# A change to a kernel

A Trainium2 kernel in raw Bass. Each change is traced through the code before it is run; then its result is given, and at the end why.

## The inputs

From the reference program:

~~~python
kernel_name = 'mk_conv_preact_d4_conv_nchw128_r2_f963cf'
~~~

The reference program's inputs, by name, type and shape:

~~~text
x: float32 [16, 64, 64, 64]
L0_conv_experts: float32 [4, 64, 64, 3, 3]
L0_conv_bias: float32 [4, 64]
L0_conv_w1: float32 [32, 64]
L0_conv_b1: float32 [32]
L0_conv_w2: float32 [4, 32]
L0_conv_b2: float32 [4]
L1_conv_w_d: float32 [64, 64, 9]
L1_conv_b_d: float32 [64]
L1_conv_w_u: float32 [64, 64, 9]
L1_conv_b_u: float32 [64]
L1_conv_w_r: float32 [64, 64, 9]
L1_conv_b_r: float32 [64]
L1_conv_w_l: float32 [64, 64, 9]
L1_conv_b_l: float32 [64]
L2_conv_qk_w: float32 [128, 64]
L2_conv_qk_b: float32 [128]
L2_conv_lepe_w: float32 [64, 1, 3, 3]
L2_conv_lepe_b: float32 [64]
L3_conv_w_d: float32 [64, 64, 9]
L3_conv_b_d: float32 [64]
L3_conv_w_u: float32 [64, 64, 9]
L3_conv_b_u: float32 [64]
L3_conv_w_r: float32 [64, 64, 9]
L3_conv_b_r: float32 [64]
L3_conv_w_l: float32 [64, 64, 9]
L3_conv_b_l: float32 [64]
~~~

## The kernel

This version passes the check below. Parts that the changes do not touch are left out, as marked.

~~~python
from contextlib import ExitStack
import concourse.bass as bass
from concourse import mybir
P = 128
B, C, H, W = 16, 64, 64, 64
HALF = 64
J = 32
GROUPS = 32
KTAPS = 9
NBLK = 5
NB = B // 2
PADJ = 2
STEPS = 63
F32 = mybir.dt.float32
F32R = mybir.dt.float32r
I32 = mybir.dt.int32
ALU = mybir.AluOpType
ACT = mybir.ActivationFunctionType
AX_X = mybir.AxisListType.X
def semaphores(nc, ctx, tag):
    taken = []
    def sem(name):
        taken.append(nc.alloc_semaphore(name=f"{tag}_{name}"))
        return taken[-1]
    def clear():
        nc.clear_and_free_semaphores(taken)
        nc.all_engine_barrier()
    ctx.callback(clear)
    return sem
def sweep_pair(nc, ctx, S, base, w_taps, biases, tag):
    def sb(name, shape, dt=F32):
        return ctx.enter_context(nc.sbuf_tensor(f"{tag}_{name}", shape, dt))
    sem = semaphores(nc, ctx, tag)
    w_raw = sb("w_raw", [P, 2, NBLK * P])
    w_hi = sb("w_hi", [P, 2, NBLK * P], F32R)
    w_lo = sb("w_lo", [P, 2, NBLK * P], F32R)
    bias = sb("bias", [P, 2])
    neg_bias = sb("neg_bias", [P, 2])
    row_b = [sb(f"row_b{p}", [P, J, NB]) for p in range(2)]
    x_hi = [sb(f"x_hi{p}", [P, J + 2 * PADJ, NB], F32R) for p in range(2)]
    x_lo = [sb(f"x_lo{p}", [P, J + 2 * PADJ, NB], F32R) for p in range(2)]
    conv = [ctx.enter_context(nc.psum_tensor(f"{tag}_conv{p}", [P, 512], F32)) for p in range(2)]
    w_zeroed = sem("w_zeroed")
    w_loaded = sem("w_loaded")
    b_loaded = sem("b_loaded")
    b_ready = sem("b_ready")
    w_hi_ready = sem("w_hi_ready")
    w_ready = sem("w_ready")
    pads_ready = sem("pads_ready")
    row_b_ready = [sem(f"row_b_ready{p}") for p in range(2)]
    conv_done = [sem(f"conv_done{p}") for p in range(2)]
    new_ready = [sem(f"new_ready{p}") for p in range(2)]
    hi_ready = [sem(f"hi_ready{p}") for p in range(2)]
    lo_ready = [sem(f"lo_ready{p}") for p in range(2)]
    def slots(p):
        return slice(base + p * NB, base + (p + 1) * NB)
    def turned(ap):
        return ap.rearrange("p j b -> p b j")
    def inner(tile):
        return turned(tile[:, PADJ:PADJ + J, :])
    def row_of(p, row):
        return S[:, slots(p), row, :]
    def sums(p):
        return turned(conv[p][:, 0:NB * J].rearrange("p (j b) -> p j b", b=NB))
    def biased(p):
        return turned(row_b[p][:, :, :])
    with nc.Block() as block:
        @block.sync
        def _(sp):
            sp.wait_ge(w_zeroed, 1)
            for k in range(2):
                blocks = w_raw[:, k, :].rearrange("p (s o c) -> p s o c", s=NBLK, o=2)
                for pi in range(2):
                    for po in range(2):
                        s0 = 1 if pi < po else 0
                        s1 = NBLK - 1 if pi > po else NBLK
                        t0 = 2 * s0 + pi - po
                        sp.dma_start(blocks[pi * HALF:(pi + 1) * HALF, s0:s1, po, :],
                                     w_taps[k][:, t0:t0 + 2 * (s1 - s0) - 1:2, :]).then_inc(w_loaded, 16)
        @block.gpsimd
        def _(pool):
            for k in range(2):
                for half in range(2):
                    pool.dma_start(bias[half * HALF:(half + 1) * HALF, k:k + 1],
                                   biases[k].rearrange("(c a) -> c a", a=1)).then_inc(b_loaded, 16)
        @block.scalar
        def _(act):
            act.wait_ge(b_loaded, 64)
            for k in range(2):
                with act.Fori(0, STEPS) as i:
                    row = act.snap(i + 1 if k == 0 else i * -1 + (STEPS - 1))
                    step = act.snap(i + (k * STEPS + 1))
                    for p in range(2):
                        act.wait_ge(hi_ready[p], step)
                        nc.scalar.activation(biased(p), row_of(p, bass.ds(row, 1)),
                                             ACT.Identity, bias=bias[:, k:k + 1]).then_inc(row_b_ready[p], 1)
        @block.vector
        def _(dve):
            nc.vector.memset(w_raw[:, :, :], 0.0).then_inc(w_zeroed, 1)
            for p in range(2):
                nc.vector.memset(x_hi[p][:, :, :].bitcast(F32), 0.0).then_inc(pads_ready, 1)
                nc.vector.memset(x_lo[p][:, :, :].bitcast(F32), 0.0).then_inc(pads_ready, 1)
            dve.wait_ge(b_loaded, 64)
            nc.vector.tensor_scalar_mul(neg_bias[:, :], bias[:, :], -1.0).then_inc(b_ready, 1)
            dve.wait_ge(pads_ready, 4)
            for p in range(2):
                nc.vector.tensor_copy(inner(x_hi[p]), row_of(p, 0)).then_inc(hi_ready[p], 1)
                dve.wait_ge(hi_ready[p], 1)
                nc.vector.tensor_tensor(inner(x_lo[p]), row_of(p, 0), inner(x_hi[p]).bitcast(F32), ALU.subtract).then_inc(lo_ready[p], 1)
            dve.wait_ge(w_loaded, 8 * 16)
            nc.vector.tensor_copy(w_hi[:, :, :], w_raw[:, :, :]).then_inc(w_hi_ready, 1)
            dve.wait_ge(w_hi_ready, 1)
            nc.vector.tensor_tensor(w_lo[:, :, :], w_raw[:, :, :], w_hi[:, :, :].bitcast(F32),
                                    ALU.subtract).then_inc(w_ready, 1)
            dve.wait_ge(b_ready, 1)
            for k in range(2):
                with dve.Fori(0, STEPS) as i:
                    row = dve.snap(i + 1 if k == 0 else i * -1 + (STEPS - 1))
                    step = dve.snap(i + (k * STEPS + 1))
                    for p in range(2):
                        new = row_of(p, bass.ds(row, 1))
                        dve.wait_ge(row_b_ready[p], step)
                        dve.wait_ge(conv_done[p], step)
                        nc.vector.scalar_tensor_tensor(
                            out=new, in0=sums(p), scalar=neg_bias[:, k:k + 1], in1=biased(p),
                            op0=ALU.max, op1=ALU.add).then_inc(new_ready[p], 1)
                        dve.wait_ge(new_ready[p], step)
                        nc.vector.tensor_scalar(inner(x_hi[p]), new, 1.0, None, ALU.mult).then_inc(hi_ready[p], 1)
                        dve.wait_ge(hi_ready[p], step + 1)
                        nc.vector.tensor_tensor(inner(x_lo[p]), new, inner(x_hi[p]).bitcast(F32), ALU.subtract).then_inc(lo_ready[p], 1)
        @block.tensor
        def _(pe):
            pe.wait_ge(w_ready, 1)
            for k in range(2):
                with pe.Fori(0, STEPS) as i:
                    step = pe.snap(i + (k * STEPS + 1))
                    for p in range(2):
                        out = conv[p][:, 0:NB * J]
                        pe.wait_ge(hi_ready[p], step)
                        for s in range(NBLK):
                            for n, w in enumerate((w_hi, w_lo)):
                                nc.tensor.matmul(out, w[:, k, s * P:(s + 1) * P], x_hi[p][:, s:s + J, :],
                                                 start=(s == 0 and n == 0), stop=False)
                        pe.wait_ge(lo_ready[p], step)
                        for s in range(NBLK):
                            mm = nc.tensor.matmul(out, w_hi[:, k, s * P:(s + 1) * P], x_lo[p][:, s:s + J, :],
                                                  start=False, stop=(s == NBLK - 1))
                        mm.then_inc(conv_done[p], 1)
def relayout(nc, ctx, S, tag):
    MOVES = [[(0, 0, 0, J), (1, 0, 0, J), (0, 1, 0, J // 2)], [(0, 1, J // 2, J), (1, 1, 0, J)]]
    sem = semaphores(nc, ctx, tag)
    moved = [sem(f"moved_{e}") for e in ("dve", "act")]
    def quarter(b, pw, ph, h0, h1):
        src = S[pw * HALF:(pw + 1) * HALF, bass.ds(b + 1, 1), :, :].rearrange("p a (h q) w -> p (a q) h w", q=2)[:, ph, h0:h1]
        dst = S[ph * HALF:(ph + 1) * HALF, bass.ds(b, 1), :, :].rearrange("p a (w q) h -> p (a q) h w", q=2)[:, pw, h0:h1]
        return dst, src
    with nc.Block() as block:
        @block.vector
        def _(dve):
            with dve.Fori(0, B) as b:
                for move in MOVES[0]:
                    nc.vector.tensor_copy(*quarter(b, *move)).then_inc(moved[0], 1)
                for m, moves in zip(moved, MOVES):
                    dve.wait_ge(m, b * len(moves) + len(moves))
        @block.scalar
        def _(act):
            with act.Fori(0, B) as b:
                for move in MOVES[1]:
                    nc.scalar.copy(*quarter(b, *move)).then_inc(moved[1], 1)
                for m, moves in zip(moved, MOVES):
                    act.wait_ge(m, b * len(moves) + len(moves))
def wait_from(eng, sem, value):
    if not isinstance(value, int) or value > 0:
        eng.wait_ge(sem, value)
CH = 4
CB = J // CH
WP = W + 2
KE = 4
HID = 32
PER_LOOP = 29
NORM_OPS = [4, 7, 10, 14]
PER = 4
TURNS = 3
GN_EPS = 1e-5
class Chain:
    def __init__(self, eng, sem):
        self.eng, self.sem, self.count, self.offset = eng, sem, 0, 0
    def step(self, instruction):
        instruction.then_inc(self.sem, 1)
        self.count += 1
        self.eng.wait_ge(self.sem, self.offset + self.count)
    def carry(self, pause):
        self.eng.tensor_tensor(pause, pause, pause, ALU.mult).then_inc(self.sem, 1)
        self.count += 1
    def mark(self, instruction):
        instruction.then_inc(self.sem, 1)
        self.count += 1
        return self.count
    def wait_for(self, mark):
        self.eng.wait_ge(self.sem, self.offset + mark)
    def turn(self, t, per_turn):
        self.offset, self.per_turn, self.start = t * per_turn, per_turn, self.count
    def leave(self, turns):
        assert self.count - self.start == self.per_turn, self.count - self.start
        self.count += (turns - 1) * self.per_turn
        self.offset = 0
NEWTON_STEPS = 11
def newton_rsqrt(eng, chain, out, guess, half_var, one_half, tmp, ready):
    for i in range(3):
        chain.step(eng.tensor_tensor(tmp, guess, guess, ALU.mult))
        chain.step(eng.tensor_tensor(tmp, tmp, half_var, ALU.mult))
        chain.step(eng.tensor_tensor(tmp, one_half, tmp, ALU.subtract))
        if i < 2:
            chain.step(eng.tensor_tensor(guess, guess, tmp, ALU.mult))
    eng.tensor_tensor(out, guess, tmp, ALU.mult).then_inc(ready, 1)
def rsqrt_guess(nc, chain, guess, half, var):
    chain.step(nc.vector.tensor_scalar(half.bitcast(I32), var.bitcast(I32), 1, None, ALU.logical_shift_right))
    chain.step(nc.vector.tensor_scalar(var, var, 0.5, None, ALU.mult))
    return nc.vector.tensor_scalar(guess.bitcast(I32), half.bitcast(I32), -1.0, float(0x5f3759df), ALU.mult, ALU.add)
def dyn_conv(nc, ctx, S, x_in, x1_out, experts, bias_k, w1, b1, w2, b2, group_avg):
    def sb(name, shape, dt=F32):
        return ctx.enter_context(nc.sbuf_tensor(f"dc_{name}", shape, dt))
    sem = semaphores(nc, ctx, "dc")
    raw = [sb(f"raw{u}", [P, J, W]) for u in range(PER)]
    xn = S[:, 0, :, :].rearrange("p a b -> p (a b)").rearrange("p (u m i w) -> p u m i w", u=2, m=2, i=CB)
    xz_hi = [sb(f"xz_hi{u}", [P, 2, CB, WP], F32R) for u in range(2)]
    xz_lo = [sb(f"xz_lo{u}", [P, 2, CB, WP], F32R) for u in range(2)]
    ex = sb("ex", [P, KE, 2 * 3, P])
    w_mix = sb("w_mix", [P, 2 * 3, P])
    w_hi = sb("w_hi", [P, 2 * 3, P], F32R)
    w_lo = sb("w_lo", [P, 2 * 3, P], F32R)
    avg = sb("avg", [P, P])
    ones = sb("ones", [HID, P])
    w1s = sb("w1s", [P, HID])
    zeros = sb("zeros", [P, W])
    bn = sb("bn", [P, 2, CH, 6])
    small = sb("small", [P, 72])
    pause = small[:, 70:71]
    b1s, h, w2s, w2h = small[0:HID, 0:1], small[0:HID, 1:2], small[0:HID, 4:8], small[0:HID, 8:12]
    b2s, bks = small[:, 12:16], small[:, 16:20]
    logit, prob, alpha, bprod = small[:, 20:24], small[:, 24:28], small[:, 28:32], small[:, 32:36]
    top, total, beff, gmean = small[:, 36:37], small[:, 37:38], small[:, 38:39], small[:, 39:40]
    stat = [small[:, 40 + 4 * i:44 + 4 * i].rearrange("p (a b) -> p a b", a=2) for i in range(3)]
    mv, me, gs = stat
    sq = small[:, 52:54]
    var = small[:, 54:56]
    guess, sq_pool, three_halves = small[:, 64:66], small[:, 66:68], small[:, 68:70]
    affine = [small[:, 56 + 4 * u:60 + 4 * u].rearrange("p (b a) -> p b a", b=2) for u in range(2)]
    conv = [ctx.enter_context(nc.psum_tensor(f"dc_conv{u}", [P, 512], F32)) for u in range(2)]
    tiny = ctx.enter_context(nc.psum_tensor("dc_tiny", [P, 512], F32))
    hid_ps, logit_ps = tiny[0:HID, 8:9], tiny[:, 16:16 + KE]
    group_ps = tiny[:, 0:4].rearrange("p (a b) -> p a b", a=2)
    consts_in, ex_zeroed, ex_in, set_up = sem("consts_in"), sem("ex_zeroed"), sem("ex_in"), sem("set_up")
    raw_in = [sem(f"raw_in{u}") for u in range(PER)]
    x1_stored, s_done = sem("x1_stored"), sem("s_done")
    xn_ready, hi_ready, lo_ready = sem("xn_ready"), sem("hi_ready"), sem("lo_ready")
    conv_done, evac_done, w_ready = sem("conv_done"), sem("evac_done"), sem("w_ready")
    me_ready, group_done, var_ready = sem("me_ready"), sem("group_done"), sem("var_ready")
    rstd_ready, affine_ready, gmean_ready = sem("rstd_ready"), sem("affine_ready"), sem("gmean_ready")
    hid_done, h_ready, w2h_ready = sem("hid_done"), sem("h_ready"), sem("w2h_ready")
    logit_done, logit_ready, prob_ready = sem("logit_done"), sem("logit_ready"), sem("prob_ready")
    dve_step, pool_step = sem("dve_step"), sem("pool_step")
    RES, INP, BOTH = slice(0, 1), slice(1, 2), slice(0, 2)
    def chunk(t, q):
        return t[:, q * CB:(q + 1) * CB, :].rearrange("p i w -> p (i w)")
    def slot_move(n, u, parity, ph, pw):
        part = slice(ph * HALF, (ph + 1) * HALF)
        dst = S[pw * HALF:(pw + 1) * HALF, bass.ds(n + 1, 1), :, :].rearrange("p a (h q) w -> p (a q) h w", q=2)[:, ph]
        src = raw[u][part, :, :].rearrange("p i (w q) -> p q i w", q=2)[:, pw]
        return dst, src, affine[parity][part, 0, RES], affine[parity][part, 1, RES]
    def cols(n):
        return INP if isinstance(n, int) and n == 0 else RES if isinstance(n, int) and n == B - 1 else BOTH
    def walk(eng, sample, chain=None, per_turn=0):
        sample(0, 0)
        sample(0, 1)
        with eng.Fori(0, TURNS) as t:
            if chain:
                chain.turn(t, per_turn)
            for k in range(2, 2 + PER):
                sample(t, k)
        if chain:
            chain.leave(TURNS)
        sample(TURNS, 2)
        sample(TURNS, 3)
    with nc.Block() as block:
        @block.sync
        def _(sp):
            def load(n, u):
                for half in range(2):
                    sp.dma_start(raw[u][half * HALF:(half + 1) * HALF, :, :],
                                 x_in[bass.ds(n, 1), :, :, half, :].rearrange("a c i w -> (a c) i w")
                                 ).then_inc(raw_in[u], 16)
            def store(n, u):
                sp.wait_ge(evac_done, n * CH + CH)
                sp.dma_start(x1_out[bass.ds(n, 1), :, :].rearrange("a p f -> (a p) f"),
                             raw[u][:, :, :].rearrange("p i w -> p (i w)")).then_inc(x1_stored, 16)
            for n in range(PER):
                load(n, n)
            with sp.Fori(0, B // PER - 1) as t:
                for u in range(PER):
                    n = t * PER + u
                    store(n, u)
                    sp.wait_ge(x1_stored, n * 16 + 16)
                    sp.wait_ge(s_done, n * 4 + 4)
                    load(n + PER, u)
            for n in range(B - PER, B):
                store(n, n % PER)
            sp.wait_ge(x1_stored, 16 * B)
        @block.gpsimd
        def _(pool):
            pool.dma_start(avg[:, :], group_avg).then_inc(consts_in, 16)
            for half in range(2):
                pool.dma_start(w1s[half * HALF:(half + 1) * HALF, :], w1).then_inc(consts_in, 16)
                pool.dma_start(bks[half * HALF:(half + 1) * HALF, :], bias_k).then_inc(consts_in, 16)
            pool.dma_start(b1s, b1.rearrange("(c a) -> c a", a=1)).then_inc(consts_in, 16)
            pool.dma_start(w2s, w2).then_inc(consts_in, 16)
            pool.dma_start(b2s, b2.rearrange("(a k) -> a k", a=1).to_broadcast([P, KE])).then_inc(consts_in, 16)
            chain = Chain(pool, pool_step)
            def rstd(r, parity, c):
                pool.wait_ge(var_ready, r + 1)
                newton_rsqrt(nc.gpsimd, chain, affine[parity][:, 0, c], guess[:, c], var[:, c], three_halves[:, c], sq_pool[:, c], rstd_ready)
            def low(n, q):
                u = q % 2
                pool.wait_ge(hi_ready, n * CH + (q + 1))
                nc.gpsimd.tensor_tensor(xz_lo[u][:, :, :, 1:W + 1], xn[:, u, :, :, :],
                                        xz_hi[u][:, :, :, 1:W + 1].bitcast(F32), ALU.subtract).then_inc(lo_ready, 1)
            def sample(t, k):
                n = t * PER + k
                low(n, 0)
                low(n, 1)
                rstd(n + 1, k % 2, cols(n))
                low(n, 2)
                low(n, 3)
            pool.wait_ge(set_up, 7)
            rstd(0, 1, INP)
            walk(pool, sample, chain, PER * NEWTON_STEPS)
            rstd(B + 1, 0, RES)
        @block.scalar
        def _(act):
            act.wait_ge(ex_zeroed, 1)
            for m, pi, po, kh in ((0, 0, 0, 1), (0, 0, 1, 0), (0, 1, 0, 2), (0, 1, 1, 1), (1, 0, 1, 2), (1, 1, 0, 0)):
                for k in range(KE):
                    act.dma_start(ex[pi * HALF:(pi + 1) * HALF, k, 3 * m:3 * m + 3, po * C:(po + 1) * C],
                                   experts[:, k, kh, :, :]).then_inc(ex_in, 16)
            def normalise(t, k, q):
                n, u, x = t * PER + k, q % 2, raw[k % PER]
                scale, shift = affine[(k + 1) % 2][:, 0, INP], affine[(k + 1) % 2][:, 1, INP]
                ev, od = slice(0, HALF), slice(HALF, P)
                act.wait_ge(affine_ready, n + 1)
                wait_from(act, lo_ready, n * CH + (q - 1))
                parts = [(slice(0, P), 0, 0, q * CB, CB), (ev, 1, 0, q * CB + 1, CB), (od, 1, 0, q * CB - 1, CB)]
                if q == 0:
                    parts[2] = (od, 1, 1, 0, CB - 1)
                    nc.scalar.activation(xn[od, u, 1, 0, :], zeros[od, :], ACT.Identity).then_inc(xn_ready, 1)
                if q == CH - 1:
                    parts[1] = (ev, 1, 0, q * CB + 1, CB - 1)
                    nc.scalar.activation(xn[ev, u, 1, CB - 1, :], zeros[ev, :], ACT.Identity).then_inc(xn_ready, 1)
                for part, m, to, at, rows in parts:
                    nc.scalar.activation(xn[part, u, m, to:to + rows, :], x[part, at:at + rows, :], ACT.Identity,
                                         bias=shift[part, :], scale=scale[part, :]).then_inc(xn_ready, 1)
            def hidden(m):
                act.wait_ge(hid_done, m + 1)
                nc.scalar.activation(h, hid_ps, ACT.Relu, bias=b1s, scale=0.5).then_inc(h_ready, 1)
            def exps(m):
                act.wait_ge(logit_ready, m + 1)
                nc.scalar.activation(prob, logit, ACT.Exp, accum_out=total).then_inc(prob_ready, 1)
            def to_slot(n, u, parity, round_):
                act.wait_ge(affine_ready, round_ + 1)
                for pw in range(2):
                    dst, src, scale, shift = slot_move(n, u, parity, 1, pw)
                    nc.scalar.activation(dst, src, ACT.Identity, bias=shift, scale=scale).then_inc(s_done, 1)
            def sample(t, k):
                n = t * PER + k
                first, last = isinstance(n, int) and n == 0, isinstance(n, int) and n == B - 1
                normalise(t, k, 1)
                normalise(t, k, 2)
                normalise(t, k, 3)
                if not last:
                    hidden(n + 1)
                if not first:
                    to_slot(n - 1, (k - 1) % PER, k % 2, n + 1)
                if not last:
                    normalise(t, k + 1, 0)
                    exps(n + 1)
            act.wait_ge(set_up, 7)
            act.wait_ge(consts_in, 8 * 16)
            hidden(0)
            normalise(0, 0, 0)
            exps(0)
            walk(act, sample)
            to_slot(B - 1, (B - 1) % PER, 0, B + 1)
        @block.tensor
        def _(pe):
            def group(r, c):
                pe.wait_ge(me_ready, r + 1)
                nc.tensor.matmul(group_ps[:, c, :], avg[:, :], me[:, c, :], start=True, stop=True).then_inc(group_done, 1)
            def hid(m):
                pe.wait_ge(gmean_ready, m + 1)
                nc.tensor.matmul(hid_ps, w1s[:, :], gmean, start=True, stop=True).then_inc(hid_done, 1)
            def logits(m):
                pe.wait_ge(w2h_ready, m + 1)
                nc.tensor.matmul(logit_ps, ones[:, :], w2h, start=True, stop=True).then_inc(logit_done, 1)
            def products_high(n, q, m):
                g, u = n * CH + q, q % 2
                if m == 0:
                    pe.wait_ge(hi_ready, g + 1)
                    wait_from(pe, evac_done, g - 1)
                    if q == 0:
                        pe.wait_ge(w_ready, n + 1)
                for dw in range(3):
                    for j, w in enumerate((w_hi, w_lo)):
                        nc.tensor.matmul(conv[u][:, :], w[:, 3 * m + dw, :], xz_hi[u][:, m, :, dw:dw + W],
                                         start=(m == dw == j == 0), stop=False)
            def products_low(n, q):
                g, u = n * CH + q, q % 2
                pe.wait_ge(lo_ready, g + 1)
                for m in range(2):
                    for dw in range(3):
                        mm = nc.tensor.matmul(conv[u][:, :], w_hi[:, 3 * m + dw, :], xz_lo[u][:, m, :, dw:dw + W],
                                              start=False, stop=(m == 1 and dw == 2))
                mm.then_inc(conv_done, 1)
            def sample(t, k):
                n = t * PER + k
                last = isinstance(n, int) and n == B - 1
                products_high(n, 0, 0)
                products_high(n, 0, 1)
                products_low(n, 0)
                group(n + 1, cols(n))
                products_high(n, 1, 0)
                products_high(n, 1, 1)
                products_low(n, 1)
                products_high(n, 2, 0)
                if not last:
                    hid(n + 1)
                products_high(n, 2, 1)
                products_low(n, 2)
                if not last:
                    logits(n + 1)
                products_high(n, 3, 0)
                products_high(n, 3, 1)
                products_low(n, 3)
            pe.wait_ge(consts_in, 8 * 16)
            pe.wait_ge(set_up, 7)
            group(0, INP)
            hid(0)
            logits(0)
            walk(pe, sample)
            group(B + 1, RES)
        @block.vector
        def _(dve):
            chain = Chain(dve, dve_step)
            marks = {}
            def input_stats(t, k, q):
                if q == 0:
                    dve.wait_ge(raw_in[k % PER], t * 32 + 32 * (k // PER + 1))
                marks["input"] = chain.mark(nc.vector.bn_stats(bn[:, 1, q, :], chunk(raw[k % PER], q)))
            def aggregate(kind, which):
                chain.wait_for(marks[kind])
                chain.carry(pause)
                chain.step(nc.vector.bn_aggr(mv[:, which, :], bn[:, which, :, :]))
            def squares(c):
                chain.step(nc.vector.tensor_tensor(sq[:, c], mv[:, c, 0], mv[:, c, 0], ALU.mult))
                nc.vector.tensor_copy(me[:, c, 0], mv[:, c, 0])
                nc.vector.tensor_tensor(me[:, c, 1], sq[:, c], mv[:, c, 1], ALU.add).then_inc(me_ready, 1)
            def group_var(r, c):
                dve.wait_ge(group_done, r + 1)
                chain.step(nc.vector.tensor_copy(gs[:, c, :], group_ps[:, c, :]))
                chain.step(nc.vector.tensor_tensor(sq[:, c], gs[:, c, 0], gs[:, c, 0], ALU.mult))
                chain.step(nc.vector.scalar_tensor_tensor(out=var[:, c], in0=gs[:, c, 1], scalar=GN_EPS, in1=sq[:, c],
                                                          op0=ALU.add, op1=ALU.subtract))
                rsqrt_guess(nc, chain, guess[:, c], sq[:, c], var[:, c]).then_inc(var_ready, 1)
            def group_affine(r, parity, c):
                dve.wait_ge(rstd_ready, r + 1)
                nc.vector.scalar_tensor_tensor(out=affine[parity][:, 1, c], in0=gs[:, c, 0], scalar=-1.0,
                                               in1=affine[parity][:, 0, c], op0=ALU.mult,
                                               op1=ALU.mult).then_inc(affine_ready, 1)
                dve.wait_ge(affine_ready, r + 1)
            def gate_mean(parity):
                nc.vector.tensor_scalar(gmean, mv[:, INP, 0], affine[parity][:, 0, INP], affine[parity][:, 1, INP],
                                        ALU.mult, ALU.add).then_inc(gmean_ready, 1)
            def to_slot(n, u, parity):
                for pw in range(2):
                    dst, src, scale, shift = slot_move(n, u, parity, 0, pw)
                    nc.vector.tensor_scalar(dst, src, scale, shift, ALU.mult, ALU.add).then_inc(s_done, 1)
            def gate_hidden(m):
                dve.wait_ge(h_ready, m + 1)
                nc.vector.tensor_scalar(w2h, w2s, h, None, ALU.mult).then_inc(w2h_ready, 1)
            def softmax_in(m):
                dve.wait_ge(logit_done, m + 1)
                chain.step(nc.vector.tensor_tensor(logit, logit_ps, b2s, ALU.add))
                chain.step(nc.vector.reduce_max(top, logit, AX_X))
                nc.vector.tensor_scalar(logit, logit, top, None, ALU.subtract).then_inc(logit_ready, 1)
            def mixing_weights(m):
                dve.wait_ge(prob_ready, m + 1)
                chain.step(nc.vector.reciprocal(total, total))
                chain.step(nc.vector.tensor_scalar(alpha, prob, total, None, ALU.mult))
            def mix(m, k):
                if k == 0:
                    added = nc.vector.tensor_scalar(w_mix[:, :, :], ex[:, 0, :, :], alpha[:, 0:1], None, ALU.mult)
                else:
                    chain.wait_for(marks["mix"])
                    added = nc.vector.scalar_tensor_tensor(out=w_mix[:, :, :], in0=ex[:, k, :, :], scalar=alpha[:, k:k + 1],
                                                           in1=w_mix[:, :, :], op0=ALU.mult, op1=ALU.add)
                marks["mix"] = chain.mark(added)
            def split_weights(m):
                wait_from(dve, conv_done, m * CH)
                chain.wait_for(marks["mix"])
                chain.step(nc.vector.tensor_copy(w_hi[:, :, :], w_mix[:, :, :]))
                nc.vector.tensor_tensor(w_lo[:, :, :], w_mix[:, :, :], w_hi[:, :, :].bitcast(F32),
                                        ALU.subtract).then_inc(w_ready, 1)
            def split_chunk(n, q):
                g, u = n * CH + q, q % 2
                dve.wait_ge(xn_ready, n * NORM_OPS[-1] + NORM_OPS[q])
                wait_from(dve, conv_done, g - 1)
                nc.vector.tensor_copy(xz_hi[u][:, :, :, 1:W + 1], xn[:, u, :, :, :]).then_inc(hi_ready, 1)
            def residual(g, u_raw, q):
                dve.wait_ge(conv_done, g + 1)
                x = chunk(raw[u_raw], q)
                nc.vector.scalar_tensor_tensor(out=x, in0=conv[q % 2][:, :], scalar=beff, in1=x,
                                               op0=ALU.add, op1=ALU.add).then_inc(evac_done, 1)
                dve.wait_ge(evac_done, g + 1)
                marks["result"] = chain.mark(nc.vector.bn_stats(bn[:, 0, q, :], x))
            def effective_bias():
                chain.step(nc.vector.tensor_tensor(bprod, bks, alpha, ALU.mult))
                chain.step(nc.vector.reduce_sum(beff, bprod, AX_X))
# ... lines 526 to 596 left out
HEADS, HD = 8, 8
QR = 8
AT_LOOP = 42
PE_TAPS = [(1, 1), (0, 1), (2, 1), (0, 0)]
DVE_TAPS = [(1, 0), (1, 2), (0, 2), (2, 0), (2, 2)]
def attention(nc, ctx, S, x1, x2, x3, consts, cos_k, sin_k, cos_q, sin_q, wqk, bqk, lepe_w, lepe_b):
    def sb(name, shape, dt=F32):
        return ctx.enter_context(nc.sbuf_tensor(f"at_{name}", shape, dt))
    sem = semaphores(nc, ctx, "at")
    xr = sb("xr", [P, J, W])
    G = sb("G", [P, J, W])
    T = sb("T", [P, J + 2, C])
# ... lines 609 to 639 left out
    bank = lambda name: ctx.enter_context(nc.psum_tensor(f"at_ps_{name}", [P, 512], F32))
# ... lines 641 to 658 left out
    RES, INP = 0, 1
    lo, hi = slice(0, HALF), slice(HALF, P)
    def walk(eng, sample, chain=None, per_turn=0):
        sample(0)
        with eng.Fori(0, B - 2) as t:
# ... lines 664 to 669 left out
    def pairs(ap):
        return ap.rearrange("p i (k e) -> p i k e", e=2)
    def table(which, b):
        return tab_k[:, which, b * 8:(b + 1) * 8, :].unsqueeze(3).to_broadcast([P, 8, J, 2])
    def angle(which, c):
        return tab_q[:, which, c * QR:(c + 1) * QR].unsqueeze(2).to_broadcast([P, QR, C])
    def bank_rows(ps):
        return ps[:, :].rearrange("p (h c) -> p h c", h=QR)
    def res_rows(c):
        return res[:, :, c * QR:(c + 1) * QR].rearrange("p c h -> p h c")
    def tap_views(t, c, out):
        kh, kw = t
        c0, c1 = (1 if kh == 0 else 0), (C - 1 if kh == 2 else C)
        return out[:, :, c0:c1], T[:, kw + c * QR:kw + (c + 1) * QR, c0 + kh - 1:c1 + kh - 1]
    def slot_move(m, g, pw):
        part = slice(g * HALF, (g + 1) * HALF)
        dst = S[pw * HALF:(pw + 1) * HALF, bass.ds(m * -1 + B, 1), :, g * 16:(g + 1) * 16].rearrange("p a h w -> p (a h) w")
        src = res[part, :, :].rearrange("p c (w q) -> p q c w", q=2)[:, pw]
        return dst, src, affine[part, 0, RES:RES + 1], affine[part, 1, RES:RES + 1]
    first = lambda m: isinstance(m, int) and m == 0
    last = lambda m: isinstance(m, int) and m == B - 1
    with nc.Block() as block:
        @block.sync
        def _(sp):
            def load_x1(m):
                sp.dma_start(xr[:, :, :].rearrange("p i w -> p (i w)"),
                             x1[bass.ds(m * -1 + (B - 1), 1), :, :].rearrange("a p f -> (a p) f")).then_inc(x1_in, 16)
            def halves(ap, m):
                return [ap[bass.ds(m * -1 + (B - 1), 1)].rearrange("a c h w -> (a c) h w")[:, :, g * J:(g + 1) * J] for g in range(2)]
            def store_x2(m):
                sp.wait_ge(x2_ready, m + 1)
                for half in range(2):
                    sp.dma_start(x2[bass.ds(m * -1 + (B - 1), 1)].rearrange("a c (i q) w -> (a c) q i w", q=2)[:, half],
                                 xr[half * HALF:(half + 1) * HALF, :, :]).then_inc(x2_stored, 16)
            load_x1(0)
            store_x2(0)
            def sample(m):
                before, after = m * 32, m + 1
                if not isinstance(m, int):
                    m = sp.snap(m)
                    before, after = sp.snap(m * 32), sp.snap(m + 1)
                if not last(m):
                    sp.wait_ge(g_ready, after)
                sp.wait_ge(x2_stored, before + 32)
                if not last(m):
                    load_x1(m + 1)
                if not first(m):
                    for q in range(2):
                        sp.wait_ge(x3_stored[q], before)
                    sp.wait_ge(s_done, before)
                for g, src in enumerate(halves(x2, m)):
                    sp.dma_start(res[g * HALF:(g + 1) * HALF, :, :], src).then_inc(res_in, 16)
                if not last(m):
                    store_x2(m + 1)
                sp.wait_ge(out_added, m * 4 + 4)
                for g in range(2):
                    for q in range(2):
                        dst = x3[bass.ds(m * -1 + (B - 1), 1), q * HALF:(q + 1) * HALF, :].rearrange(
                            "a p (i w) -> (a p) i w", i=J)[:, :, g * J:(g + 1) * J]
                        src = res[g * HALF:(g + 1) * HALF, :, :].rearrange("p (i q) w -> p q i w", q=2)[:, q]
                        sp.dma_start(dst, src).then_inc(x3_stored[q], 16)
            walk(sp, sample)
            for q in range(2):
                sp.wait_ge(x3_stored[q], 32 * B)
        @block.gpsimd
        def _(pool):
# ... lines 736 to 750 left out
            def rstd(kind, r):
                pool.wait_ge(var_ready[kind], r + 1)
                c = slice(kind, kind + 1)
                newton_rsqrt(nc.gpsimd, chain, affine[:, 0, c], guess[:, c], var[:, c], three_halves[:, c], sq_pool[:, c], rstd_ready[kind])
            def to_result(m, c):
                if c == 0:
                    pool.wait_ge(res_in, m * 32 + 32)
                pool.wait_ge(lepe_ready, m * 4 + (c + 1))
                nc.gpsimd.tensor_tensor(res_rows(c), res_rows(c), lepe[c % 2], ALU.add).then_inc(out_added, 1)
            pool.wait_ge(consts_in, 16 * 16)
            pool.wait_ge(set_up, 6)
# ... lines 762 to 771 left out
            def q_sin(m, c):
                g = m * 4 + c
                pool.wait_ge(qz_ready, g + 1)
                wait_from(pool, out_done, g)
                nc.gpsimd.tensor_tensor(qs[:, :, :], qe[c % 2][:, :, :], angle(1, c), ALU.mult).then_inc(qs_ready, 1)
# ... lines 777 to 797 left out
            def normalise(m):
                act.wait_ge(affine_ready[INP], m + 1)
                wait_from(act, kv_done, m * 4)
                nc.scalar.activation(G[:, :, :].rearrange("p (i g) w -> p g i w", g=2),
                                     xr[:, :, :].rearrange("p (g i) w -> p g i w", g=2), ACT.Identity, bias=affine[:, 1, INP:INP + 1],
                                     scale=affine[:, 0, INP:INP + 1]).then_inc(g_ready, 1)
# ... lines 804 to 814 left out
            def expand(m, c):
                g = m * 4 + c
                act.wait_ge(rz_ready, g + 1)
                wait_from(act, out_done, g)
                nc.scalar.activation(rzx[:, :, :].rearrange("p (t h) (k e) -> p t h k e", h=2, e=HD),
                                     rz[:, :, :].rearrange("p t (h k) -> p t h k", h=2).unsqueeze(4).to_broadcast([P, 4, 2, HEADS, HD]),
                                     ACT.Identity).then_inc(rzx_ready, 1)
            def first_tap(m, c):
                if c == 0:
                    act.wait_ge(kv_done, m * 4 + 4)
                wait_from(act, out_added, m * 4 + (c - 1))
                t = DVE_TAPS[0]
                out, x = tap_views(t, c, lepe[c % 2])
                w = lw[:, 3 * t[0] + t[1]:3 * t[0] + t[1] + 1]
                nc.scalar.activation(out, x, ACT.Identity, bias=lb, scale=w).then_inc(lepe_begun, 1)
            def copy_turned(m, b):
                if b == 0:
                    wait_from(act, q_done, m * 4)
                    wait_from(act, lepe_done, m * 4)
                    wait_from(act, taps_done, m * 4)
                act.wait_ge(tr_done, m * 4 + (b + 1))
                nc.scalar.copy(T[:, 1 + 8 * b:9 + 8 * b, :], bank_rows(tk_ps[b % 2])).then_inc(t_ready, 1)
            def edges(m):
                act.wait_ge(t_ready, m * 6 + 4)
                nc.scalar.copy(T[hi, 0, :], T[lo, J, :]).then_inc(t_ready, 1)
                nc.scalar.copy(T[lo, J + 1, :], T[hi, 1, :]).then_inc(t_ready, 1)
            def k_exp(m, b):
                g = m * 4 + b
                act.wait_ge(kt_ready, g + 1)
                wait_from(act, kk_ready, g - 1)
                nc.scalar.activation(ke[b % 2][:, :, :], kt[b % 2][:, :, :], ACT.Exp).then_inc(ke_ready, 1)
                act.wait_ge(ke_ready, g + 1)
                nc.scalar.activation(kt[b % 2][:, :, :], kt[b % 2][:, :, :], ACT.Relu).then_inc(kr_ready, 1)
            def to_slot(m):
                act.wait_ge(affine_ready[RES], m + 1)
                for pw in range(2):
                    dst, src, scale, shift = slot_move(m, 1, pw)
                    nc.scalar.activation(dst, src, ACT.Identity, bias=shift, scale=scale).then_inc(s_done, 8)
# ... lines 853 to 885 left out
            def group(kind, r):
                pe.wait_ge(me_ready[kind], r + 1)
                nc.tensor.matmul(group_ps[:, kind, :], avg, me[:, kind, :], start=True, stop=True).then_inc(group_done[kind], 1)
# ... lines 889 to 899 left out
            def q_chunk(m, c):
                g = m * 4 + c
                if c == 0:
                    pe.wait_ge(t_ready, m * 6 + 6)
                wait_from(pe, qr_ready, g)
                nc.tensor.matmul(q_ps[:, :], wq[:, :], T[:, 1 + c * QR:1 + (c + 1) * QR, :],
                                 start=True, stop=True).then_inc(q_done, 1)
            def tap(m, c, i):
                if i == 0:
                    wait_from(pe, lepe_ready, m * 4 + (c - 1))
                out, x = tap_views(PE_TAPS[i], c, bank_rows(out_ps[c % 2]))
                mm = nc.tensor.matmul(out, diag[:, i, :], x, start=(i == 0), stop=False)
                if i == len(PE_TAPS) - 1:
                    mm.then_inc(lepe_done, 1)
# ... lines 914 to 923 left out
            def z_spread(m, c):
                g = m * 4 + c
                pe.wait_ge(rzx_ready, g + 1)
                wait_from(pe, qz_ready, g)
                for i in range(4):
                    mm = nc.tensor.transpose(zb_ps[:, i * P:(i + 1) * P], rzx[:, i * 2:i * 2 + 2, :], ident)
                mm.then_inc(zb_done, 1)
# ... lines 931 to 956 left out
            def rotate(m):
                pe.wait_ge(ab_ready, m + 1)
                nc.tensor.matmul(rot_ps[0], rot1, ab[:, :], start=True, stop=True)
                nc.tensor.matmul(rot_ps[1], rot2, ab[:, :], start=True, stop=True)
                nc.tensor.matmul(ks_ps, same_j, ks, start=True, stop=True).then_inc(rot_done, 1)
# ... lines 962 to 1020 left out
        def _(dve):
            chain = Chain(dve, dve_step)
            marks = {}
            def part_stats(kind, x, q):
                nc.vector.bn_stats(bn[:, kind, q, :], x).then_inc(dve_step, 1)
                chain.count += 1
            def stats(kind):
# ... lines 1028 to 1032 left out
                nc.vector.tensor_copy(me[:, c, 0], mv[:, c, 0])
                nc.vector.tensor_tensor(me[:, c, 1], sq[:, c], mv[:, c, 1], ALU.add).then_inc(me_ready[kind], 1)
            def group_var(kind, r):
                c = slice(kind, kind + 1)
# ... lines 1037 to 1039 left out
                chain.step(nc.vector.scalar_tensor_tensor(out=var[:, c], in0=gs[:, c, 1], scalar=GN_EPS, in1=sq[:, c],
                                                          op0=ALU.add, op1=ALU.subtract))
                rsqrt_guess(nc, chain, guess[:, c], sq[:, c], var[:, c]).then_inc(var_ready[kind], 1)
            def group_affine(kind, r):
                c = slice(kind, kind + 1)
                dve.wait_ge(rstd_ready[kind], r + 1)
                nc.vector.scalar_tensor_tensor(out=affine[:, 1, c], in0=gs[:, c, 0], scalar=-1.0,
                                               in1=affine[:, 0, c], op0=ALU.mult, op1=ALU.mult).then_inc(affine_ready[kind], 1)
            def add_x1(m):
                dve.wait_ge(x1_in, m * 16 + 16)
                nc.vector.tensor_tensor(xr[:, :, :], xr[:, :, :],
                                        S[:, bass.ds(m * -1 + (B - 1), 1), :, :].rearrange("p a w i -> p i (a w)"),
                                        ALU.add).then_inc(x2_ready, 1)
            def input_stats(m, q):
                if q == 0:
                    dve.wait_ge(x2_ready, m + 1)
                part_stats(INP, xr[:, q * 8:(q + 1) * 8, :].rearrange("p i w -> p (i w)"), q)
            def result_stats(m, q):
                if q == 0:
                    dve.wait_ge(out_added, m * 4 + 4)
                part_stats(RES, res[:, q * 16:(q + 1) * 16, :].rearrange("p i w -> p (i w)"), q)
            def to_slot(m):
                group_affine(RES, m)
                dve.wait_ge(affine_ready[RES], m + 1)
                for pw in range(2):
                    dst, src, scale, shift = slot_move(m, 0, pw)
                    nc.vector.tensor_scalar(dst, src, scale, shift, ALU.mult, ALU.add).then_inc(s_done, 8)
            def k_bias(m, b):
                g = m * 4 + b
                dve.wait_ge(k_done, g + 1)
                wait_from(dve, kv_done, g - 1)
                nc.vector.tensor_tensor(kt[b % 2][:, :, :], tk_ps[b % 2][:, :].rearrange("p (i j) -> p i j", i=8),
                                        bk[:, :].unsqueeze(1).to_broadcast([P, 8, W]), ALU.add).then_inc(kt_ready, 1)
            def k_elu(m, b):
                g = m * 4 + b
                k = kt[b % 2]
                dve.wait_ge(kr_ready, g + 1)
                nc.vector.scalar_tensor_tensor(out=k[:, :, :], in0=ke[b % 2][:, :, :], scalar=1.0, in1=k[:, :, :],
                                               op0=ALU.min, op1=ALU.add).then_inc(kk_ready, 1)
            def k_cos(m, b):
                g = m * 4 + b
# ... lines 1081 to 1088 left out
            def q_elu(m, c):
                g = m * 4 + c
                q = qe[c % 2]
                dve.wait_ge(qr_ready, g + 1)
                nc.vector.scalar_tensor_tensor(out=q[:, :, :], in0=q[:, :, :], scalar=1.0, in1=qr[c % 2][:, :, :],
                                               op0=ALU.min, op1=ALU.add).then_inc(qq_ready, 1)
            def z_eps(m, c):
                dve.wait_ge(z_done, m * 4 + (c + 1))
                marks["z"] = chain.mark(nc.vector.tensor_scalar(rz[:, :, :], zt_ps, 1e-6, None, ALU.add))
            def z_inverse(m, c):
                chain.wait_for(marks["z"])
                nc.vector.reciprocal(rz[:, :, :], rz[:, :, :]).then_inc(rz_ready, 1)
            def q_scale(m, c):
                g = m * 4 + c
                q = qe[c % 2]
                dve.wait_ge(zb_done, g + 1)
                nc.vector.tensor_tensor(q[:, :, :], q[:, :, :], bank_rows(zb_ps), ALU.mult).then_inc(qz_ready, 1)
            def q_cos(m, c):
                g = m * 4 + c
                dve.wait_ge(qz_ready, g + 1)
                nc.vector.tensor_tensor(qr[c % 2][:, :, :], qe[c % 2][:, :, :], angle(0, c), ALU.mult).then_inc(qc_ready, 1)
            def tap(m, c, i):
# ... lines 1111 to 1115 left out
                else:
                    chain.wait_for(marks["tap"])
                done = nc.vector.scalar_tensor_tensor(out=out, in0=x, scalar=w, in1=out, op0=ALU.mult, op1=ALU.add)
                if i < len(DVE_TAPS) - 1:
                    marks["tap"] = chain.mark(done)
                else:
                    done.then_inc(taps_done, 1)
            def lepe_sum(m, c):
                g = m * 4 + c
                dve.wait_ge(taps_done, g + 1)
                dve.wait_ge(out_done, g + 1)
                nc.vector.tensor_tensor(lepe[c % 2], lepe[c % 2], bank_rows(out_ps[c % 2]), ALU.add).then_inc(lepe_ready, 1)
            def weights(m):
                dve.wait_ge(rot_done, m + 1)
                chain.step(nc.vector.tensor_copy(ks, ks_ps))
                nc.vector.tensor_scalar(km[:, :], mask[:, 0:P:HD], ks, None, ALU.mult).then_inc(km_ready, 1)
                for i in range(2):
                    nc.vector.tensor_tensor(kvw[:, i, :].rearrange("p (g e) -> p g e", g=2),
                                            rot_ps[i].unsqueeze(1).to_broadcast([P, 2, W]),
                                            mask.rearrange("p (g e) -> p g e", g=2), ALU.mult).then_inc(kvw_ready, 1)
            def kv_out(m):
                dve.wait_ge(kv_done, m * 4 + 4)
                chain.step(nc.vector.tensor_copy(ks, ksp_ps))
                nc.vector.tensor_copy(ab[:, :], ab_ps[:, 0:W]).then_inc(ab_ready, 1)
# ... lines 1140 to 1227 left out
            for i, t in enumerate(PE_TAPS):
                w = lw[:, 3 * t[0] + t[1]:3 * t[0] + t[1] + 1]
                nc.vector.tensor_scalar(diag[:, i, :], ident, w, None, ALU.mult).then_inc(set_up, 1)
            add_x1(0)
            for q in range(4):
# ... lines 1233 to 1242 left out
def attention_constants():
    import numpy as np
    p = np.arange(P)
    j, g = p % HALF, p // HALF
    avg = (j[:, None] // 2 == j[None] // 2) * 0.25
    ident = np.eye(P)
    mask = (g[:, None] == g[None]) * (j[:, None] // HD == j[None] // HD) / float(H * W)
    rot1, rot2 = np.zeros((P, P)), np.zeros((P, P))
    for d in range(W):
        for out in (d, d + HALF):
# ... lines 1253 to 1257 left out
            rot2[HALF + d, out] = 1
    same_j = j[:, None] == j[None]
    mats = np.stack([avg, ident, mask, rot1, rot2, same_j], 1).astype(np.float32)
    theta = (1.0 / np.float32(10000.0) ** (np.arange(W // 2, dtype=np.float32) / np.float32(W // 2))).astype(np.float32)
    angles = np.arange(H, dtype=np.float32)[:, None] * theta
    i, gg = np.arange(J) // 2, np.arange(J) % 2
    h_k = 2 * (i + 16 * gg)[None, :] + g[:, None]
    h_q = 32 * g[:, None] + np.arange(J)[None, :]
    ak = angles[h_k]
    aq = angles[h_q, (j // 2)[:, None]]
    f = lambda a: np.ascontiguousarray(a.astype(np.float32))
    return f(mats), f(np.cos(ak)), f(np.sin(ak)), f(np.cos(aq)), f(np.sin(aq))
BUFS = 4
def x3_loads(nc, x3, x3_buf, loaded):
    with nc.Block() as block:
        @block.sync
        def _(sp):
            for n in range(BUFS):
                sp.dma_start(x3_buf[n][:, :, :].rearrange("p i w -> p (i w)"), x3[n]).then_inc(loaded[n], 16)
def final_sum(nc, ctx, S, x3, out, x3_buf, loaded):
    out_buf = [ctx.enter_context(nc.sbuf_tensor(f"fs_out{u}", [P, J, W], F32)) for u in range(BUFS)]
# ... lines 1279 to 1281 left out
    PARTS = [[(0, 0), (1, 0), (0, 1)], [(1, 1)]]
    COUNT = 3
    def walk(eng, sample):
        for u in range(BUFS):
            sample(u, 0, u)
        with eng.Fori(0, B // BUFS - 1) as t:
            for u in range(BUFS):
                sample(t * BUFS + (u + BUFS), t + 1, u)
    def part_sum(which, eng, n, u, half, parity):
        rows = slice(half * 16, half * 16 + 16)
        src, dst = slice(parity * HALF, (parity + 1) * HALF), slice(half * HALF, (half + 1) * HALF)
        eng.tensor_tensor(out_buf[u][dst, :, :].rearrange("p (i q) w -> p q i w", q=2)[:, parity],
                          x3_buf[u][src, rows, :],
                          S[src, bass.ds(n, 1), :, rows].rearrange("p a w i -> p i (a w)"),
                          ALU.add).then_inc(added[which], COUNT // len(PARTS[which]))
    with nc.Block() as block:
        @block.sync
        def _(sp):
            with sp.Fori(0, B // BUFS - 1) as t:
                for u in range(BUFS):
                    n = t * BUFS + u
                    summed = sp.snap(n * COUNT + COUNT)
                    sp.wait_ge(added[0], summed)
                    sp.wait_ge(added[1], summed)
                    sp.dma_start(x3_buf[u][:, :, :].rearrange("p i w -> p (i w)"),
                                 x3[bass.ds(n + BUFS, 1)].rearrange("a p f -> (a p) f")).then_inc(loaded[u], 16)
        @block.scalar
        def _(act):
            with act.Fori(0, B // BUFS) as t:
                for u in range(BUFS):
                    n = t * BUFS + u
                    summed = act.snap(n * COUNT + COUNT)
                    act.wait_ge(added[0], summed)
                    act.wait_ge(added[1], summed)
                    for half in range(2):
                        act.dma_start(out[bass.ds(n, 1), :, half * J:(half + 1) * J, :].rearrange("a c h w -> (a c) (h w)"),
                                      out_buf[u][half * HALF:(half + 1) * HALF, :, :].rearrange("p h w -> p (h w)")
                                      ).then_inc(stored[u], 16)
            for u in range(BUFS):
                act.wait_ge(stored[u], 32 * (B // BUFS))
        @block.vector
        def _(dve):
            def sample(n, t, u):
                dve.wait_ge(loaded[u], t * 16 + 16)
                wait_from(dve, stored[u], t * 32)
                for half, parity in PARTS[0]:
                    part_sum(0, nc.vector, n, u, half, parity)
            walk(dve, sample)
        @block.gpsimd
        def _(pool):
            def sample(n, t, u):
                pool.wait_ge(loaded[u], t * 16 + 16)
                wait_from(pool, stored[u], t * 32)
                for half, parity in PARTS[1]:
                    part_sum(1, nc.gpsimd, n, u, half, parity)
            walk(pool, sample)
def build(nc, a, out):
    x1 = nc.dram_tensor("x1_scratch", [B, P, J * W], F32, kind="Internal").ap()
    x2 = nc.dram_tensor("x2_scratch", [B, C, H, W], F32, kind="Internal").ap()
    x3 = nc.dram_tensor("x3_scratch", [B, P, J * W], F32, kind="Internal").ap()
    with ExitStack() as whole:
        S = whole.enter_context(nc.sbuf_tensor("S", [P, B + 1, H, J], F32))
# ... lines 1344 to 1359 left out
        x3_buf = [whole.enter_context(nc.sbuf_tensor(f"x3_buf{u}", [P, J, W], F32)) for u in range(BUFS)]
        loaded = [nc.alloc_semaphore(name=f"x3_loaded{u}") for u in range(BUFS)]
# ... lines 1362 to 1379 left out
def kernel(**inputs):
# ... lines 1381 to 1384 left out
    aps = {k: nc.dram_tensor(k, v.shape, mybir.dt.from_np(v.dtype), kind="ExternalInput").ap() for k, v in arrays.items()}
    out = nc.dram_tensor("out", [B, C, H, W], F32, kind="ExternalOutput").ap()
# ... lines 1387 to 1390 left out
~~~

## The check

Each version is built for the chip and then run in the instruction-level simulator with its race detector on. The run must end, and the outputs must be finite and agree with the reference within bounds. A version can fail by a data race, a semaphore race, a deadlock, NaN or inf, wrong values, a read of memory that it has not written, or a refusal by the build. The simulator fills memory that was never written with NaN and refuses most reads of bytes that still belong to an earlier tile.

## Change 1, to the kernel above

~~~diff
--- before.py
+++ after.py
@@ -121,12 +121,11 @@
                         new = row_of(p, bass.ds(row, 1))
                         dve.wait_ge(row_b_ready[p], step)
                         dve.wait_ge(conv_done[p], step)
-                        nc.vector.scalar_tensor_tensor(
-                            out=new, in0=sums(p), scalar=neg_bias[:, k:k + 1], in1=biased(p),
-                            op0=ALU.max, op1=ALU.add).then_inc(new_ready[p], 1)
+                        for out, done in ((inner(x_hi[p]), hi_ready[p]), (new, new_ready[p])):
+                            nc.vector.scalar_tensor_tensor(out=out, in0=sums(p), scalar=neg_bias[:, k:k + 1], in1=biased(p),
+                                                           op0=ALU.max, op1=ALU.add).then_inc(done, 1)
+                        dve.wait_ge(hi_ready[p], step + 1)
                         dve.wait_ge(new_ready[p], step)
-                        nc.vector.tensor_scalar(inner(x_hi[p]), new, 1.0, None, ALU.mult).then_inc(hi_ready[p], 1)
-                        dve.wait_ge(hi_ready[p], step + 1)
                         nc.vector.tensor_tensor(inner(x_lo[p]), new, inner(x_hi[p]).bitcast(F32), ALU.subtract).then_inc(lo_ready[p], 1)
         @block.tensor
         def _(pe):
~~~

### Trace

1. The diff has one hunk, in the vector loop of `sweep_pair`.
 - The single `scalar_tensor_tensor` into `new` becomes a loop of two. The first writes `inner(x_hi[p])` and increments `hi_ready[p]`. The second writes `new` and increments `new_ready[p]`.
 - The `tensor_scalar(inner(x_hi[p]), new, 1.0, ...)` and its increment of `hi_ready[p]` are removed. `dve.wait_ge(hi_ready[p], step + 1)` moves ahead of `dve.wait_ge(new_ready[p], step)`.
 - Touched: `x_hi[p]`, row `row` of S, PSUM `conv[p]`, `row_b[p]`, `neg_bias`, `hi_ready`, `new_ready`.

2. Operand legality of the new instruction. `out` is `inner(x_hi[p])`, an F32R SBUF view of shape [128, 8, 32], the same view that the removed instruction wrote. `in0` is one PSUM input, `in1` is SBUF `biased(p)`, and `scalar` is a [128, 1] column. That is one PSUM tensor input, as in the old form. Shapes agree: `sums(p)` and `biased(p)` are both [128, 8, 32].

3. Value. `new` is max(conv, -bias) + (x + bias). The old `x_hi` was that fp32 value times 1.0 written as F32R, and now the same expression is written as F32R directly. `x_lo` is still `new` minus `x_hi`, so the pair still sums to `new`. The arithmetic gives no wrong value by itself.

4. Counts. The prologue takes `hi_ready[p]` to 1 and `lo_ready[p]` to 1. Trip i=0, k=0 has step=1: `hi_ready` goes to 2 and `new_ready` to 1, and the waits ask for 2 and 1. Middle trip i=31: step=32, values 33 and 32. Last trip k=1, i=62: step=126, values 127 and 126. All waits can be met, so no deadlock comes from the counts.

5. Does writing `x_hi[p]` early collide with PE readers? `dve.wait_ge(conv_done[p], step)` precedes it. `conv_done` is incremented by the last low matmul, and matmuls complete in program order as the Trainium skill's TensorE page says. Reads of `x_hi[p]` and `x_lo[p]` for that step are over. This closes.

6. Does the `x_lo` subtraction see finished data? It reads `new` and `x_hi[p]`, and both waits stand before it. This closes as well.

7. Who else consumes `hi_ready[p]`? ACT does: `act.wait_ge(hi_ready[p], step)`, then `activation(biased(p), row_of(...))`, which overwrites `row_b[p]`. PE does too: `pe.wait_ge(hi_ready[p], step)`, then a matmul with `start=(s == 0 and n == 0)` into `conv[p]`. In the old code the increment came from an instruction issued after `dve.wait_ge(new_ready[p], step)`, so it implied that the reads of `conv[p]` and `row_b[p]` were finished. What does it imply now?

8. Trip step=1, p=0. The first `scalar_tensor_tensor` completes and `hi_ready[0]` becomes 2. The second one, which still reads `sums(0)` and `biased(0)`, follows it on DVE, and its own increment goes only to `new_ready[0]`. PE for step=2, p=0 waits for `hi_ready[0]` at 2. Its own earlier work (p=1 of step 1) needs nothing from the second instruction. It then writes `conv[0][:, 0:256]`. The wait on `lo_ready[p]` comes only after ten high matmuls. Nothing orders those writes after the second DVE read of the same bytes.

9. ACT for step=2, p=0 waits for `hi_ready[0]` at 2 and writes `row_b[0]`, which the second DVE instruction reads through `biased(0)`. ACT never waits on `new_ready` or `lo_ready`, so this pair is unordered too. Its read is row 2 of S while DVE writes row 1, so S itself does not collide there.

10. Can p=1 work in between hide it? PE and ACT may still be on p=1 of step 1, which could delay them in time, but no semaphore makes that an order against the second DVE instruction of p=0. For p=1 the same holds at step=2, where PE and ACT wait for `hi_ready[1]` at 2. The pairs recur at every step through 125, the k turn included. The PSUM page also treats a TensorE write beside a VectorE read of one bank and quadrant as a collision.

11. Weighing. Counts, legality and values hold. The fault is the early `hi_ready[p]`, which releases the overwriting of `conv[p]` and `row_b[p]` while the second `scalar_tensor_tensor` is unprotected. These pairs lack an order on every schedule and occur at the first trip. Wrong values could follow, but the race would be met first. The forecast is a data race.

Verdict before the run: it fails with a data race (chance of passing: 4 in 100).

### Result

The version failed with a data race.

~~~text
PsumBankConflict: PSUM bank conflict (core 0): PE WRITE(L1du_conv0) and the earlier DVE READ(L1du_conv0) both use PSUM bank 0, partitions 0-31, and nothing orders them: the earlier instruction is DVE instruction #795 and engine PE is only synchronized with DVE instructions through #794.
Prior Instruction I-3096 : DVE TensorScalarPtr out=[dt.float32@S_set:R[DVE_tmp_3094][[34816, 128], [2048, 8], [1, 32]]] in=[dt.float32@L1du_conv0_set:[[512, 128], [1, 8], [8, 32]], dt.float32@L1du_neg_bias_set:[[2, 128], [1, 1]], dt.float32@L1du_row_b0_set:[[256, 128], [1, 8], [8, 32]]] op0=AluOpType.max reverse0=False op1=AluOpType.add reverse1=False apply_transpose=False is_tensor_scalar_addr=False is_scalar_tensor_tensor=True is_tensor_tensor_scan=False negate_second_output=False  update:S[L1du_new_ready0]++1
Current Instruction I-3171 :  PE Matmult wait:S[L1du_hi_ready0]>=R[PE_tmp_3168] out=[dt.float32@L1du_conv0_set:[[512, 128], [1, 256]]] in=[dt.float32r@L1du_x_hi0_set:[[288, 128], [1, 256]], dt.float32r@L1du_w_hi_set:[[1280, 128], [1, 128]]] start_tensor_calc=True stop_tensor_calc=False tile_size=(128, 128) tile_position=(0, 0) 
~~~

## Trying a fix

Step 8 found this fault: PE's Matmult waits for `L1du_hi_ready0`, which covers DVE only through #794, while #795, updating `L1du_new_ready0`, still reads `L1du_conv0`. `hi_ready[p]` must come from the later of the two reads; swapping the pair also closes step 9's `row_b[p]`.

~~~diff
--- before.py
+++ after.py
@@ -122,5 +122,5 @@
                         dve.wait_ge(row_b_ready[p], step)
                         dve.wait_ge(conv_done[p], step)
-                        for out, done in ((inner(x_hi[p]), hi_ready[p]), (new, new_ready[p])):
+                        for out, done in ((new, new_ready[p]), (inner(x_hi[p]), hi_ready[p])):
                             nc.vector.scalar_tensor_tensor(out=out, in0=sums(p), scalar=neg_bias[:, k:k + 1], in1=biased(p),
                                                            op0=ALU.max, op1=ALU.add).then_inc(done, 1)
~~~

The `hi_ready[p]` increment now belongs to the second `scalar_tensor_tensor`, so PE and ACT are ordered after both reads of `conv[p]` and `row_b[p]`. This relies on DVE completing in order, as the printed `me_ready` pattern also does. Both waits remain before the `x_lo` subtraction, and the counts and buffer space are unchanged. The main remaining risk is a value difference in the direct F32R write, which the first failure could have hidden. Chance of passing: 93 in 100.

The patched version passed the check.

The pass confirms that the swapped pair meets the check's order and value bounds; the patched version was not run on a chip. The swap cures the fault with no added wait. It gives up only the early `hi_ready[p]`: PE and ACT can no longer start while the second `scalar_tensor_tensor` reads, an overlap that was the hazard itself. The direct write of `x_hi[p]` stays. No other printed place needs the mend.

## Why change 1 failed

The rule comes from the message and the Trainium skill's PSUM page: two engines on one bank and quadrant need an order. Before the change, `hi_ready[p]` came from the `tensor_scalar` issued after `dve.wait_ge(new_ready[p], step)`, so it implied that the one reader of `conv[p]` had finished. A chip is exposed too: a TensorE write overlapping that read raises `PSUM_COLLISION` and can spoil the data read. How often the two overlap in time was not measured.

The trace in hindsight. The forecast was right. Steps 7 and 8 decided it, and both hold. Recounted, the last trip has step 62 + 64 = 126, `hi_ready` 127 and `new_ready` 126. The result settles the `conv[p]` race. The `row_b[p]` race of step 9 was not reported, since the run stopped at the PSUM pair, but the code supports it. The patched version does not have it: the `hi_ready[p]` that ACT awaits now comes from the later of the two readers. The reported pair rests on printed lines alone.

To carry over. When one instruction is split in two that read the same inputs and only the first raises an existing semaphore, list each waiter on that semaphore and check whether it overwrites an input that the second still reads, or, from another engine, touches a PSUM bank and quadrant that the second still uses.
